# A change to a kernel

A Trainium2 kernel in raw Bass. Each change is traced through the code before it is run; then its result is given, and at the end why.

## The inputs

From the reference program:

~~~python
kernel_name = 'mk_gnn_preln_d2_gnn_r16_56b960'
~~~

The reference program's inputs, by name, type and shape:

~~~text
x: float32 [6250, 256]
src: int32 [100000]
dst: int32 [100000]
edge_weight1: float32 [100000, 1]
node_vec1: float32 [6250, 1]
L0_gnn_Wq: float32 [256, 256]
L0_gnn_bq: float32 [256]
L0_gnn_Wk: float32 [256, 256]
L0_gnn_bk: float32 [256]
L0_gnn_Wv: float32 [256, 256]
L0_gnn_bv: float32 [256]
L1_gnn_att_w1: float32 [513, 256]
L1_gnn_att_b1: float32 [256]
L1_gnn_att_w2: float32 [256, 1]
L1_gnn_att_b2: float32 [1]
L1_gnn_mlp_w1: float32 [256, 256]
L1_gnn_mlp_b1: float32 [256]
L1_gnn_mlp_w2: float32 [256, 256]
L1_gnn_mlp_b2: float32 [256]
~~~

## The kernel

This version passes the check below. Parts that the changes do not touch are left out, as marked.

~~~python
import itertools
import math
from contextlib import ExitStack
import concourse.bass as bass
from concourse import mybir
F32 = mybir.dt.float32
BF16 = mybir.dt.bfloat16
I32 = mybir.dt.int32
I16 = mybir.dt.int16
ALU = mybir.AluOpType
ACT = mybir.ActivationFunctionType
AX = mybir.AxisListType
P = 128
NODES, DIM, HEADS = 6250, 256, 8
DH = DIM // HEADS
EDGES = 100000
SPAN = 2
ROWS = P - 1
STRIPES = (slice(0, P - 16), slice(P - 16, ROWS))
NB = -(-NODES // ROWS)
NP_ = NB * ROWS
ET = -(-EDGES // (SPAN * P)) * SPAN
# ... lines 23 to 27 left out
AW = HEADS * HD
TW = DIM + 1
# ... lines 30 to 32 left out
FAR = 50.0
SCORE = 1.0 / math.sqrt(DH)
G = 8
class Links:
    def __init__(self, eng, sem, base=0):
        self.eng, self.sem, self.base, self.n = eng, sem, base, 0
    def mark(self, ins):
        ins.then_inc(self.sem, 1)
        self.n += 1
    def wait(self, back=0):
        self.eng.wait_ge(self.sem, self.base + (self.n - back))
class Mem:
    pass
class Stage(ExitStack):
# ... lines 47 to 53 left out
    def gather_sem(self, m, name):
        return m.ctx.enter_context(self.nc.semaphore(f"{self.tag}_{name}"))
# ... lines 56 to 100 left out
LOW, HIGH = 7, 17
# ... lines 102 to 108 left out
    b, last = t >> (level - LOW), (ET - 1) >> (level - LOW)
    return 1.0 if b % 2 == 1 or b == last else -1.0
def signs(nc, m):
    with Stage(nc, "signs") as ctx:
        lane_i = ctx.enter_context(nc.sbuf_tensor("signs_lane", [P, 1], I32))
        put, made = ctx.sem("put"), ctx.sem("made")
        with nc.Block() as block:
            @block.gpsimd
            def _(pool):
# ... lines 118 to 123 left out
                for level in LEVELS:
                    row, size = m.sign[:, level - LOW - 1, :], 1 << (level - LOW)
# ... lines 126 to 150 left out
def sort_edges(nc, m, tag, key_in, other_in, weighed, span, e):
    with Stage(nc, tag) as ctx:
        sb = lambda n, s, d: ctx.enter_context(nc.sbuf_tensor(f"{tag}_{n}", s, d))
        pb = lambda n, s: ctx.enter_context(nc.psum_tensor(f"{tag}_{n}", s, F32))
        sem = ctx.sem
        W = 2 if weighed else 1
        SC, N = steps_cols(span), steps_cols(span) * P * span * P
# ... lines 158 to 173 left out
        junk = sb("junk", [P, ET // span], F32)
        tile_i = sb("tile_i", [P, SC], I32)
        offT = sb("offT", [SC, P], I16)
        got = sb("got", [P, SC, span, W, P], I32)
# ... lines 178 to 189 left out
        rows = lambda ap: ap.rearrange("p (j e) -> p j e", e=P)
        flat = lambda t: t.rearrange("p b n -> p (b n)")
        with nc.Block() as block:
# ... lines 193 to 433 left out
            def _(pool):
# ... lines 435 to 437 left out
                for j in range(SC):
                    pool.indirect_dma_start(out=got[:, j].rearrange("p i w e -> p (i w e)"), out_offset=None,
                                            in_=e.rec.rearrange("(u i) w e -> u (i w e)", i=span),
                                            in_offset=bass.IndirectOffsetOnAxis(ap=tile_i[:, j:j + 1], axis=0)).then_inc(got_in, 16)
# ... lines 442 to 470 left out
        self.eng, self.ns, self.ln = eng, ns, ln
# ... lines 472 to 474 left out
    def ts(self, out, a, s1, s2, op0, op1=None):
        if op1 is None:
            self.do(self.ns.tensor_scalar(out, a, s1, None, op0))
        else:
            self.do(self.ns.tensor_scalar(out, a, s1, s2, op0, op1))
    def tt(self, out, a, b, op):
        self.do(self.ns.tensor_tensor(out, a, b, op))
    def recip(self, out, a):
        self.do(self.ns.reciprocal(out, a))
def node_stage(nc, m, tag, kind):
    with Stage(nc, tag) as ctx:
        sb = lambda n, s, d=F32: ctx.enter_context(nc.sbuf_tensor(f"{tag}_{n}", s, d))
        pb = lambda n, s: ctx.enter_context(nc.psum_tensor(f"{tag}_{n}", s, F32))
# ... lines 488 to 499 left out
        if mid:
            xt = [sb("xt", [P, RB, DIM])]
            xc = sb("xc", [P, RB, DIM])
            junk = sb("junk", [P, 2, DIM], BF16)
            zs = sb("zs", [P, 2, RB * HEADS])
            rowst = sb("rowst", [P, RB, XW])
        else:
# ... lines 507 to 514 left out
            junk = sb("junk", [P, 2, DIM], BF16)
# ... lines 516 to 518 left out
        w_in, blank, x_used, h_used, dv, ask, answer, turned, evac, hready, proj, proj_used, rows_ready, rows_out = (
# ... lines 520 to 530 left out
        with nc.Block() as block:
# ... lines 532 to 578 left out
            def _(dve):
# ... lines 580 to 595 left out
                def project(biases, outs):
                    dve.sem_inc(hready, 1)
                    for b in range(RB):
                        dve.wait_ge(proj, passes[0] * RB + b + 1)
                        for n, (bi, o) in enumerate(zip(biases, outs)):
                            bank = pj[:, (b % 2) * 2 + n // 2, (n % 2) * DIM:(n % 2 + 1) * DIM]
# ... lines 602 to 642 left out
                def mid_round(i):
                    x_new = xt[0]
                    area = m.acc_l0[:, i * RB * AW:(i + 1) * RB * AW]
# ... lines 646 to 802 left out
            def _(pe):
# ... lines 804 to 811 left out
                for tp in range(ROUNDS * PASSES):
# ... lines 813 to 816 left out
                    for b in range(RB):
# ... lines 818 to 820 left out
                        for slot, n in enumerate((0, 1, 2) if qkv else (0, 1) if mid else (tp % 2,)):
                            bank = pj[:, (b % 2) * 2 + slot // 2, (slot % 2) * DIM:(slot % 2 + 1) * DIM]
# ... lines 823 to 827 left out
def mid_stage(nc, m):
    with Stage(nc, "mid") as ctx:
        sb = lambda n, s, d=F32: ctx.enter_context(nc.sbuf_tensor(f"mid_{n}", s, d))
        pb = lambda n, s: ctx.enter_context(nc.psum_tensor(f"mid_{n}", s, F32))
# ... lines 832 to 838 left out
        ln_st = sb("ln", [P, 2, 5, RB])
        shares = sb("shares", [P, 2, RB])
        zs = sb("zs", [P, 2, RB * HEADS])
        junk, junk2 = sb("junk", [P, 2, DIM], BF16), sb("junk2", [P, 2, DIM], BF16)
# ... lines 843 to 854 left out
        exists = lambda g: 0 <= g < ROUNDS
        NEGM, VAR, ROOT, RSTD, SHIFT = range(5)
# ... lines 857 to 1095 left out
def fin_stage(nc, m):
    with Stage(nc, "fin") as ctx:
        sb = lambda n, s, d=F32: ctx.enter_context(nc.sbuf_tensor(f"fin_{n}", s, d))
        pb = lambda n, s: ctx.enter_context(nc.psum_tensor(f"fin_{n}", s, F32))
# ... lines 1100 to 1102 left out
        vec, rest = sb("vec", [3, 2 * DIM]), sb("rest", [3, 2 * DIM])
# ... lines 1104 to 1108 left out
        row = sb("row", [P, 8, NB])
        st = sb("st", [P, 12, NB])
        tmp = sb("tmp", [P, 10, RB])
        junk, junk_o, junk_y = (sb(n, [P, 2, DIM], BF16) for n in ("junk", "junk_o", "junk_y"))
# ... lines 1113 to 1127 left out
        LATE = 11
# ... lines 1129 to 1391 left out
    def __init__(self, eng, tag, off, top, most=G):
        self.eng, self.off, self.top = eng, off, top
# ... lines 1394 to 1402 left out
SG = G // SPAN
WSTEPS = P // HEADS
WG = WSTEPS // G
WINDOWS = SUPER * SPAN // WSTEPS
AGROUPS = WINDOWS * WG
RING = 5
LAG = WG + 1
BODY = RING * WG
AROUNDS = AGROUPS // BODY
assert ET % SPAN == 0 and WINDOWS * WSTEPS == SUPER * SPAN and AROUNDS * BODY == AGROUPS and WG == 2
class Turn:
    def __init__(self, i, h):
        self.i, self.h = i, h
        self.static = isinstance(i, int)
    def plus(self, d):
        q, h = divmod(self.h + d, BODY)
        return Turn(self.i + q if q else self.i, h)
    def exists(self):
        return not self.static or 0 <= self.n < AGROUPS
    @property
    def n(self):
        return self.i * BODY + self.h
    @property
    def window(self):
        return self.i * (BODY // WG) + self.h // WG
    @property
    def slot(self):
        return self.h % RING
    @property
    def wslot(self):
        return self.h // WG
    def turns(self, places):
        return self.i * (BODY // places) + self.h // places + 1
def each_turn(eng, period, extra):
    for h in range(BODY):
        period(Turn(0, h))
    with eng.Fori(1, AROUNDS - 1) as i:
        for h in range(BODY):
            period(Turn(i, h))
    for h in range(BODY):
        period(Turn(AROUNDS - 1, h))
    for h in range(extra):
        period(Turn(AROUNDS, h))
def attention(nc, m, edges):
    with Stage(nc, "at") as ctx:
        sb = lambda n, s, d=F32: ctx.enter_context(nc.sbuf_tensor(f"at_{n}", s, d))
        pb = lambda n, s: ctx.enter_context(nc.psum_tensor(f"at_{n}", s, F32))
        sem = ctx.sem
        SLOT = G * 2 * DIM
        spare = [m.big[:, n * SLOT:(n + 1) * SLOT] for n in range(3)] + [m.tab_c[:, n * SLOT:(n + 1) * SLOT] for n in range(2)]
# ... lines 1453 to 1455 left out
        COLS = BODY
        col = sb("col", [P, COLS, G, 2], I32)
        hot = sb("hot", [P, 2, G, P])
# ... lines 1459 to 1473 left out
        junk = sb("junk", [P, 2, WSTEPS])
# ... lines 1475 to 1479 left out
        col_in = [sem(f"col_in{h}") for h in range(COLS)]
        pen_in = [sem(f"pen_in{h}") for h in range(BODY // WG)]
        got = [ctx.gather_sem(m, f"got{h}") for h in range(RING)]
# ... lines 1483 to 1487 left out
        def window_of(t):
            if t.h % WG:
                return None
            w = t.plus(-WG)
            return w if w.exists() else None
        with nc.Block() as block:
            @block.sync
            def _(sp):
                sp.dma_start(off[:, :], edges.off[0:1, 0:SUPER]).then_inc(c_in, 16)
                sp.dma_start(blk[:, :], edges.blk[0:1, 0:1 + SUPER].to_broadcast([P, 1 + SUPER])).then_inc(c_in, 16)
                def fetch_col(t):
                    if not t.exists():
                        return
                    if t.plus(-COLS).exists():
                        sp.wait_ge(hot_in, t.plus(-COLS).n + 1)
                        sp.wait_ge(weighed, 2 * t.plus(-COLS).n + 2)
                    sp.dma_start(col[:, t.h, :, :], edges.cols[:, bass.ds(t.n * G, G), :]).then_inc(col_in[t.h], 16)
                def fetch(t):
# ... lines 1506 to 1509 left out
                    if t.h % WG == 0:
                        if t.plus(-BODY).exists():
                            sp.wait_ge(readied, t.plus(-BODY).window * 3 + 3)
                        sp.dma_start(pens[:, t.wslot, :],
                                     edges.pens[bass.ds(t.window * WSTEPS, WSTEPS), :].unsqueeze(1).to_broadcast([WSTEPS, HEADS, PEN])).then_inc(pen_in[t.wslot], 16)
                        sp.dma_start(breaks[:, t.wslot, :, :],
                                     edges.pens[bass.ds(t.window * WSTEPS, WSTEPS), P + 1:P + 3].unsqueeze(0).to_broadcast([HEADS, WSTEPS, 2])).then_inc(pen_in[t.wslot], 16)
# ... lines 1517 to 1520 left out
            def _(pool):
                def gather_rows(t):
                    pool.wait_ge(col_in[t.h], (t.i + 1) * 16)
                    pool.sem_inc(m.nothing, 1)
                    for k in range(G):
                        if k % (G // 2) == 0 and t.plus(-RING).exists():
                            pool.wait_ge(weighed, 2 * t.plus(-RING).n + 1 + k // (G // 2))
                            pool.sem_inc(m.nothing, 1)
                        pool.indirect_dma_start(out=ring[t.slot][:, k, :], out_offset=None, in_=m.d_qv,
                                                in_offset=bass.IndirectOffsetOnAxis(ap=col[:, t.h, k, 0:1], axis=0)).then_inc(got[t.slot], 16)
                each_turn(pool, gather_rows, 0)
            @block.tensor
            def _(pe):
                TE = nc.tensor
                pe.wait_ge(c_in, 32)
                pe.wait_ge(made, 7)
                starts = Starts(pe, "at_pe", off, (NB - 1) * AW, 2)
                def near(t, p):
# ... lines 1539 to 1543 left out
                    if p == 0:
                        pe.wait_ge(hotT_in, t.n + 1)
                    before = t.plus(-1)
                    if before.exists():
                        pe.wait_ge(mixed, before.n * SG + p + 1)
# ... lines 1549 to 1552 left out
                def sums(t, p):
                    if not t.exists():
                        return
                    if p == 0:
                        pe.wait_ge(hot_in, t.n + 1)
                        pe.wait_ge(z_in, t.n + 1)
# ... lines 1559 to 1568 left out
                    last.then_inc(out_in, 1)
                def chain(t, w, p):
                    n = w.window
                    if p == 0:
# ... lines 1573 to 1575 left out
                        TE.transpose(pT[:, 0:P], sc.rearrange("p k h -> p (k h)"), m.ident[:, :]).then_inc(t1_in, 1)
                    if p == 1:
# ... lines 1578 to 1580 left out
                        TE.matmul(ps[0:HEADS, 0:2 * WSTEPS], sel[:, :], ends.rearrange("p v k -> p (v k)"), start=True, stop=True).then_inc(m1_in, 1)
# ... lines 1582 to 1586 left out
                    if p == 3:
                        pe.wait_ge(cleared, n + 1)
                        TE.transpose(ps[:, P:2 * P], shifted[:, :], m.ident[:, :]).then_inc(t2_in, 1)
                        pe.wait_ge(readied, 3 * n + 3)
                        TE.matmul(ps[:, 2 * P:2 * P + HEADS], first[:, :], scale[:, :], start=True, stop=True).then_inc(m3_in, 1)
                def period(t):
                    w = window_of(t)
                    old = t.plus(-LAG - 1)
                    for p in range(SG):
                        sums(old, p)
                        near(t if p < 2 else t.plus(1), (p + 2) % SG)
                        if w:
                            chain(t, w, p)
                near(Turn(0, 0), 0)
                near(Turn(0, 0), 1)
                each_turn(pe, period, LAG + 1)
            @block.scalar
            def _(act):
                A = nc.scalar
                one = m.ones[:, 0:1]
                def hot_columns(t):
                    if not t.exists():
                        return
                    act.wait_ge(bc_in[t.h % 2], t.turns(2) * 16)
                    A.activation(hotT[:, t.h % 2, :], hotT[:, t.h % 2, :], ACT.Abs, bias=m.minus_lane[:, 0:1]).then_inc(far_cols, 1)
                    act.wait_ge(far_cols, t.n + 1)
                    A.activation(hotT[:, t.h % 2, :], hotT[:, t.h % 2, :], ACT.Relu, scale=-1.0, bias=one).then_inc(hotT_in, 1)
                def hot_rows(t):
                    if not t.exists():
                        return
                    act.wait_ge(col_in[t.h], (t.i + 1) * 16)
                    if t.plus(-2).exists():
                        act.wait_ge(out_in, t.plus(-2).n * SG + SG)
                    for k in range(G):
                        A.activation(hot[:, t.h % 2, k, :], m.ramp[:, :], ACT.Abs, scale=-1.0,
                                     bias=col[:, t.h, k, 1:2].bitcast(F32)).then_inc(far_rows, 1)
                    act.wait_ge(far_rows, t.n * G + G)
                    A.activation(hot[:, t.h % 2], hot[:, t.h % 2], ACT.Relu, scale=-1.0, bias=one).then_inc(hot_in, 1)
                def weights(w):
                    n = w.window
                    act.wait_ge(m3_in, n + 1)
                    act.wait_ge(t2_in, n + 1)
                    if w.plus(-BODY).exists():
                        act.wait_ge(weighed, 2 * (w.plus(-BODY).n + WG))
                    A.activation(pw[:, w.wslot].rearrange("p k h -> p (k h)"), ps[:, P:2 * P], ACT.Exp, scale=SCORE).then_inc(p_in, 1)
# ... lines 1632 to 1634 left out
                def weight_sums(t):
                    if not t.exists():
                        return
                    act.wait_ge(p_in, t.window + 1)
                    k0 = (t.h % WG) * G
                    A.copy(pv[:, t.h % 2, :, :, DH], pw[:, t.wslot, k0:k0 + G, :]).then_inc(z_in, 1)
                def period(t):
                    hot_columns(t.plus(1))
                    hot_rows(t.plus(-LAG))
                    weight_sums(t.plus(-LAG))
                    w = window_of(t)
                    if w:
                        weights(w)
                hot_columns(Turn(0, 0))
                each_turn(act, period, LAG + 1)
            @block.vector
            def _(dve):
                V = nc.vector
                halves = m.ident[:, :].rearrange("p (k h) -> p k h", h=HEADS)
                V.tensor_reduce(pick[:, :], halves, axis=AX.X, op=ALU.add).then_inc(made, 1)
                V.tensor_reduce(sel[:, :], halves.rearrange("p k h -> p h k"), axis=AX.X, op=ALU.add).then_inc(made, 1)
                V.tensor_copy(selT[:, :, :], m.ident[0:HEADS, 0:HEADS].unsqueeze(1).to_broadcast([HEADS, WSTEPS, HEADS])).then_inc(made, 1)
                V.memset(carry[:, :], -BIG).then_inc(made, 1)
                V.memset(m.area[:, 0:DIM], 0.0).then_inc(made, 1)
                V.memset(m.area.rearrange("p (b a) -> p b a", a=AW)[:, :, DIM:AW], 0.0).then_inc(made, 1)
                dve.wait_ge(c_in, 32)
                V.tensor_tensor(keep[:, :], blk[:, 1:1 + SUPER], blk[:, 0:SUPER], ALU.is_equal).then_inc(made, 1)
                dve.wait_ge(made, 7)
                starts = Starts(dve, "at_dve", off, (NB - 1) * AW, SG)
                HEAD0, TAIL0 = 0, WSTEPS + 2
                def weigh(t, half):
                    if not t.exists():
                        return
                    if half == 0:
                        dve.wait_ge(p_in, t.window + 1)
                        if t.plus(-2).exists():
                            dve.wait_ge(out_in, t.plus(-2).n * SG + SG)
                    k = slice(half * (G // 2), (half + 1) * (G // 2))
                    k0 = (t.h % WG) * G + half * (G // 2)
                    V.tensor_tensor(pv[:, t.h % 2, k, :, 0:DH], ring[t.slot][:, k, DIM:2 * DIM].rearrange("p k (h d) -> p k h d", d=DH),
                                    pw[:, t.wslot, k0:k0 + G // 2, :].unsqueeze(3).to_broadcast([P, G // 2, HEADS, DH]), ALU.mult).then_inc(weighed, 1)
                def rescale(t, at):
                    dve.wait_ge(fac_in, t.window + 1)
                    block_at = m.acc_l0[:, bass.ds(at, AW)].rearrange("p (h d) -> p h d", d=HD)
# ... lines 1679 to 1681 left out
                    dve.wait_ge(rescaled, t.window + 1)
                def mult(t, p):
                    if not t.exists():
                        return
                    if p == 0:
                        dve.wait_ge(got[t.slot], t.turns(RING) * (16 * G))
# ... lines 1688 to 1690 left out
                    V.tensor_tensor(prod[:, SPAN * p:SPAN * p + SPAN, :], ring[t.slot][:, SPAN * p:SPAN * p + SPAN, 0:DIM],
                                    kx[:, p, :].rearrange("p (a d) -> p a d", a=SPAN), ALU.mult).then_inc(mixed, 1)
                def score(t, half):
                    if not t.exists():
                        return
                    k = slice(half * (G // 2), (half + 1) * (G // 2))
                    k0 = (t.h % WG) * G + half * (G // 2)
                    dve.wait_ge(mixed, t.n * SG + (half + 1) * (SG // 2))
                    if t.h % WG == 0 and half == 0 and t.plus(-1).exists():
                        dve.wait_ge(t1_in, t.window)
                    V.tensor_reduce(sc[:, k0:k0 + G // 2, :].rearrange("p k h -> p (k h)"), prod[:, k, :].rearrange("p k (h d) -> p (k h) d", d=DH),
                                    axis=AX.X, op=ALU.add).then_inc(scored, 1)
                def add(t, p, at):
                    if not t.exists():
                        return
                    dve.wait_ge(out_in, t.n * SG + p + 1)
                    row = m.acc_l0[:, bass.ds(at[p], AW)]
                    if p or t.plus(-1).exists():
                        dve.wait_ge(summed, t.n * SG + p)
                    V.scalar_tensor_tensor(row, row, keep[:, bass.ds(t.n * SG + p, 1)], out[:, p % 2, 0:AW], ALU.mult, ALU.add).then_inc(summed, 1)
                def runs_alone(w):
                    n = w.window
                    pen = pens[:, w.wslot, :]
                    dve.wait_ge(pen_in[w.wslot], (w.i + 1) * 32)
# ... lines 1715 to 1718 left out
                    V.tensor_tensor(ends[:, :, :], pick[:, :].unsqueeze(1).to_broadcast([P, 2, WSTEPS]),
                                    bcast(runs.rearrange("p v e -> p (v e)")[:, P - 1:P + 1], WSTEPS), ALU.mult).then_inc(ended, 1)
                def carries(w):
                    n = w.window
# ... lines 1723 to 1725 left out
                    at = lambda v: ps[0:HEADS, v * WSTEPS:(v + 1) * WSTEPS]
                    V.tensor_tensor_scan(carry[:, HEAD0 + 1:HEAD0 + 1 + WSTEPS], breaks[:, w.wslot, :, 0], at(0), carry[:, HEAD0:HEAD0 + 1], ALU.add, ALU.max).then_inc(carried, 1)
                    V.tensor_tensor_scan(carry[:, TAIL0 - 1:TAIL0 - 1 + WSTEPS][:, ::-1], breaks[:, w.wslot, ::-1, 1], at(1)[:, ::-1], -BIG, ALU.add, ALU.max).then_inc(carried, 1)
                def maxima(w):
                    n = w.window
                    pen = pens[:, w.wslot, :]
                    dve.wait_ge(m2_in, n + 1)
                    for v in range(2):
                        V.tensor_tensor_reduce(out=junk[:, v, :], in0=ps[:, (4 + v) * WSTEPS:(5 + v) * WSTEPS], in1=pick[:, :], scale=1.0, scalar=0.0,
# ... lines 1735 to 1743 left out
                    V.tensor_tensor(shifted[:, :], pT[:, 0:P], top[:, :], ALU.subtract).then_inc(cleared, 1)
                    V.scalar_tensor_tensor(drop[:, :], carry[:, HEAD0:HEAD0 + 1], pen[0:HEADS, 0:1], top[0:HEADS, 0:1], ALU.add, ALU.subtract).then_inc(readied, 1)
                    dve.wait_ge(readied, 3 * n + 2)
                    V.tensor_scalar(scale[:, :], m.ident[0:HEADS, 0:HEADS], drop[:, 0:1], None, ALU.mult).then_inc(readied, 1)
                    V.tensor_copy(carry[:, HEAD0:HEAD0 + 1], carry[:, HEAD0 + WSTEPS:HEAD0 + WSTEPS + 1]).then_inc(taken, 1)
                def period(t):
                    w = window_of(t)
                    ready, old = t.plus(-LAG), t.plus(-LAG - 1)
                    at = None
                    if old.exists():
                        starts.fetch(old.n * SG, SG)
                        at = starts.values(0, SG)
                    for p in range(SG):
                        mult(t, p)
                        if p == 0 and old.exists() and old.h % WG == 0:
                            rescale(old, at[0])
                        add(old, p, at)
# ... lines 1761 to 1766 left out
                each_turn(dve, period, LAG + 1)
class PoolSmall(Small):
    def __init__(self, m, eng, ns, ln):
        super().__init__(eng, ns, ln)
        self.m = m
    def do(self, ins):
        self.ln.mark(ins)
        self.ln.wait()
        self.eng.sem_inc(self.m.nothing, 1)
XB = DIM + 2
XW = XB + DIM
def messages(nc, m, edges):
    with Stage(nc, "ms") as ctx:
# ... lines 1780 to 1802 stand in the diff
        hot = sb("hot", [P, G, P])
        blk = hot.rearrange("p k n -> p (k n)")[:, 0:1 + SUPER]
        keep = sb("keep", [P, SUPER])
        col = sb("col", [P, BODY, G, 3], I32)
        nb2 = sb("nb2", [P, 1])
        junk = sb("junk", [P, 2, DIM], BF16)
        near_a = pb("near_a", [P, 4, 512])
        near_c = pb("near_c", [P, 2, 512])
# ... lines 1811 to 1820 stand in the diff
                return None
            w = t.plus(-WG)
            return w if w.exists() else None
# ... lines 1824 to 1829 stand in the diff
                sp.dma_start(off, edges.off[0:1, 0:SUPER]).then_inc(c_in, 16)
                sp.dma_start(blk, edges.blk[0:1, 0:1 + SUPER].to_broadcast([P, 1 + SUPER])).then_inc(c_in, 16)
                sp.dma_start(r_aw2, m.in_aw2.rearrange("n o -> o n").to_broadcast([P, DIM])).then_inc(c_in, 16)
                sp.dma_start(nb2[:, :], m.in_ab2.unsqueeze(0).to_broadcast([P, 1])).then_inc(c_in, 16)
                sp.dma_start(m.tab_c[ROWS:P].rearrange("o (b d) -> o b d", d=TW)[:, :, 0:DIM],
                             m.in_aw1[2 * DIM:2 * DIM + 1, :].unsqueeze(1).to_broadcast([1, NB, DIM])).then_inc(c_in, 16)
                def fetch_col(t):
                    if not t.exists():
                        return
                    old = t.plus(-BODY)
                    if old.exists():
# ... lines 1841 to 1854 stand in the diff
                GP = nc.gpsimd
                PER = 10
# ... lines 1857 to 1909 stand in the diff
            def _(pe):
                TE = nc.tensor
                pe.wait_ge(c_in, 80)
                starts = Starts(pe, "ms_pe", off, (NB - 1) * TW, 2)
                def near(t, p):
                    if not t.exists():
                        return
                    if p % 2 == 0:
                        starts.fetch(t.n * SG + p, 2)
                    at = starts.values(p % 2, 1)[0]
                    if p == 0:
                        pe.wait_ge(hotT_in, t.n + 1)
                        pe.wait_ge(bc_in[t.h % 2], t.turns(2) * 48)
                    before, q = pair_before(t, p, 2)
                    if before.exists():
                        pe.wait_ge(apart, before.n * SG + q + 1)
                        if p % 2:
# ... lines 1927 to 1940 stand in the diff
                    if not t.exists():
                        return
                    if p == 0:
                        pe.wait_ge(a_in, WG * t.window + WG)
                    pe.wait_ge(weighted, t.n * G + SPAN * p + SPAN)
                    before, q = pair_before(t, p, 2)
                    if before.exists():
# ... lines 1948 to 1977 stand in the diff
                        return
                    act.wait_ge(apart, t.n * SG + p + 1)
                    for k in range(SPAN):
                        n = t.n * G + SPAN * p + k
# ... lines 1982 to 1988 stand in the diff
                    act.wait_ge(ab_in, n + 1)
                    AC.activation(R, R, ACT.Sqrt).then_inc(root_in, 1)
# ... lines 1991 to 1996 stand in the diff
                    AC.activation(LN, Z, ACT.Ln, bias=one).then_inc(ln_in, 1)
                def period(t):
                    w = window_of(t)
                    silu(t, 0)
                    squares(t, 0)
                    silu(t, 1)
                    if w:
                        chain(w)
                    squares(t, 1)
                    silu(t, 2)
                    squares(t, 2)
                    silu(t, 3)
                    squares(t, 3)
                each_turn(act, period, WG)
            @block.vector
            def _(dve):
                V = nc.vector
                dve.wait_ge(c_in, 80)
                V.tensor_tensor(keep[:, :], blk[:, 1:1 + SUPER], blk[:, 0:SUPER], ALU.is_equal).then_inc(made, 1)
                V.tensor_scalar(nb2[:, :], nb2[:, :], -1.0, None, ALU.mult).then_inc(made, 1)
                V.memset(m.acc_l1[:, 0:TW], 0.0).then_inc(made, 1)
                dve.wait_ge(made, 3)
                starts = Starts(dve, "ms_dve", off, (NB - 1) * TW, SG)
                PER = 13
# ... lines 2021 to 2034 stand in the diff
                        return
                    part = hotT[0:ROWS, t.h % 2, :]
                    dve.wait_ge(bc_in[t.h % 2], t.turns(2) * 48)
                    V.tensor_scalar(part, part, m.lane[0:ROWS, 0:1], None, ALU.is_equal).then_inc(hotT_in, 1)
                def hot_rows(t, p):
                    if not t.exists():
                        return
                    if p == 0:
                        dve.wait_ge(c_ready, t.window + 1)
                    if t.plus(-1).exists():
                        dve.wait_ge(out_in, t.plus(-1).n * SG + p + 1)
                    for k in (SPAN * p, SPAN * p + 1):
                        at = (t.h % WG) * G + k
                        V.tensor_scalar(hot[:, k, :], m.ramp[:, :], col[:, t.h, k, 1:2].bitcast(F32), cs[:, t.wslot, at:at + 1],
                                        ALU.is_equal, ALU.mult).then_inc(weighted, 1)
                def attention_sums(t, p):
                    if not t.exists():
                        return
# ... lines 2053 to 2059 stand in the diff
                    if not t.exists():
                        return
                    n = t.n * SG + p
                    dve.wait_ge(out_in, n + 1)
                    row = m.acc_l1[:, bass.ds(at, TW)]
                    if p or t.plus(-1).exists():
                        dve.wait_ge(summed, n)
                    V.scalar_tensor_tensor(row, row, keep[:, bass.ds(n, 1)], out[:, p % 2, 0:TW], ALU.mult, ALU.add).then_inc(summed, 1)
                def angles(w):
# ... lines 2069 to 2082 stand in the diff
                    for rows, k in groups:
                        ln.mark(V.tensor_tensor(E[:, k], DD[:, k], rows[:, :, DIM], ALU.subtract))
                    ln.wait()
                    ln.mark(V.tensor_scalar(T, E, 0.5, 1.0 + EPS, ALU.mult, ALU.max))
                    ln.wait()
                    ln.mark(V.tensor_scalar(A, T, 1.0, None, ALU.subtract))
                    ln.wait()
                    V.scalar_tensor_tensor(R, T, 1.0, A, ALU.add, ALU.mult).then_inc(ab_in, 1)
                    ln.mark(V.scalar_tensor_tensor(U, A, 2.0, own, ALU.add, ALU.mult))
                    ln.wait()
                    ln.mark(V.tensor_tensor(U, U, E, ALU.add))
                    ln.wait()
                    ln.mark(V.tensor_tensor(U, U, A, ALU.mult))
                    ln.wait()
                    ln.mark(V.tensor_tensor(NN, U, DD, ALU.add))
                    ln.wait()
                    V.tensor_scalar(NN, NN, EPS, None, ALU.max).then_inc(nn_in, 1)
                    assert ln.n == PER, (ln.n, PER)
                def radii(w):
                    dve.wait_ge(root_in, 2 * w.window + 2)
                    V.tensor_tensor(Z, A, R, ALU.add).then_inc(z_in, 1)
                def shares(w):
                    n = w.window
                    dve.wait_ge(norm_in, n + 1)
                    dve.wait_ge(ex_in, n + 1)
                    V.scalar_tensor_tensor(DEN, EX, 1.0, NN, ALU.add, ALU.mult).then_inc(rden_in, 1)
# ... lines 2109 to 2115 stand in the diff
                        if p == 0 and w:
                            angles(w)
                        if p == 1:
                            hot_columns(t.plus(1))
                        done, q = pair_before(old, p, 2)
                        if done.exists():
                            add(done, q, starts.values(q, 1)[0])
                        if p == 1 and old.exists():
                            starts.fetch(old.n * SG, SG)
                        hot_rows(old, p)
                        if w and p == 1:
                            radii(w)
# ... lines 2128 to 2134 stand in the diff
_OUTS = [((NODES, DIM), "float32")]
def program(nc, ins, out):
    m = Mem()
    (m.in_x, m.in_src, m.in_dst, m.in_w, m.in_wq, m.in_bq, m.in_wk, m.in_bk, m.in_wv, m.in_bv, m.in_aw1, m.in_ab1,
     m.in_aw2, m.in_ab2, m.in_mw1, m.in_mb1, m.in_mw2, m.in_mb2) = ins
    m.out = out
    with ExitStack() as ctx:
        sb = lambda n, s, d=F32: ctx.enter_context(nc.sbuf_tensor(n, s, d))
        m.ctx = ctx
        dr = lambda n, s, d=F32: nc.dram_tensor(n, s, d).ap()
        m.ramp, m.lane = sb("ramp", [P, P]), sb("lane", [P, 1])
        m.step_no = sb("step_no", [P, SCOL])
        m.minus, m.minus_lane = sb("minus", [P, 1]), sb("minus_lane", [P, 1])
        m.ones, m.ident, m.neg_ln2 = sb("ones", [P, P]), sb("ident", [P, P]), sb("neg_ln2", [P, 1])
        m.nothing = ctx.enter_context(nc.semaphore("nothing"))
        m.d_qv, m.d_x1, m.d_xr = dr("d_qv", (NP_, 2 * DIM)), dr("d_x1", (NP_, DIM)), dr("d_xr", (NP_, XW))
        by_dst, by_src = Mem(), Mem()
        with ExitStack() as early:
# ... lines 2153 to 2156 left out
            for tag, e, key, other, weighed, span, stride in (("by_dst", by_dst, m.in_dst, m.in_src, False, SPAN, AW),
                                                              ("by_src", by_src, m.in_src, m.in_dst, True, SPAN, TW)):
# ... lines 2159 to 2169 left out
        TAB, AREA = NB * TW, (NB + 1) * AW
        m.big = sb("big", [P, TAB + TW + AREA + TAB])
        m.acc_l1, m.tab_a = m.big[:, 0:TAB], m.big[:, TW:TW + TAB]
        m.area = m.big[:, TW + TAB:TW + TAB + AREA]
        m.acc_l0, m.keys = m.area[:, 0:NB * AW], m.area[:, AW:AREA]
        m.kept_h0, m.kept_mink = m.area[:, AREA - 2 * NB:AREA - NB], m.area[:, AREA - NB:AREA]
        m.tab_c = m.big[:, TW + TAB + AREA:TW + TAB + AREA + TAB]
# ... lines 2177 to 2205 left out
~~~

## The check

Each version is built for the chip and then run in the instruction-level simulator with its race detector on. The run must end, and the outputs must be finite and agree with the reference within bounds. A version can fail by a data race, a semaphore race, a deadlock, NaN or inf, wrong values, a read of memory that it has not written, or a refusal by the build. The simulator fills memory that was never written with NaN and refuses most reads of bytes that still belong to an earlier tile. The race detector takes semaphore waits and drains, with what follows from them, as order. Queue order serves between TensorE's matmuls and transposes, except in the row-tile case below; on another engine it does not order a compute instruction's write after an earlier compute instruction's read, whatever the distance. It also counts as data races, when nothing orders them, two engines on one PSUM bank and 32-partition quadrant, reads included; two matmuls from different row tiles of one tiling mode into one bank and quadrant; and two Pool instructions in which different Q7 cores both read or both write the same 16 partitions, the cores being counted from each operand's start partition. A wait on an engine's compute instruction covers its earlier compute instructions. Most reads of SBUF or PSUM bytes last written under another tensor's name are refused, padding included.

## Change 1, to the kernel above

~~~diff
--- before.py
+++ after.py
@@ -1780,23 +1780,23 @@
         sb = lambda n, s, d=F32: ctx.enter_context(nc.sbuf_tensor(f"ms_{n}", s, d))
         pb = lambda n, s: ctx.enter_context(nc.psum_tensor(f"ms_{n}", s, F32))
         sem = ctx.sem
-        SLOT = G * XW
-        IN_AREA = 3
-        more = sb("more", [P, (RING - IN_AREA) * SLOT])
-        spare = [m.area[:, n * SLOT:(n + 1) * SLOT] for n in range(IN_AREA)] + [more[:, n * SLOT:(n + 1) * SLOT] for n in range(RING - IN_AREA)]
-        far = [t.rearrange("p (k c) -> p k c", c=XW) for t in spare]
-        rest = [IN_AREA * SLOT]
+        PAIRS, DSLOT, LATE = 10, G * TW, WG + 2
+        far = m.area[:, 0:PAIRS * SPAN * XW].rearrange("p (k c) -> p k c", c=XW)
+        rest = [PAIRS * SPAN * XW]
+        more = sb("more", [P, (RING - 1) * DSLOT])
         def rest_of_area(n):
             rest[0] += n
             assert rest[0] <= m.area.shape[1] - 2 * NB
             return m.area[:, rest[0] - n:rest[0]]
+        apart_rows = [rest_of_area(DSLOT)] + [more[:, n * DSLOT:(n + 1) * DSLOT] for n in range(RING - 1)]
+        dd = [t.rearrange("p (k c) -> p k c", c=TW) for t in apart_rows]
         WSLOTS = BODY // WG
         r_aw2 = rest_of_area(DIM)
-        given = rest_of_area(2 * WSLOTS * WSTEPS).rearrange("p (v w k) -> p v w k", v=2, w=WSLOTS)
+        given = rest_of_area(3 * WSLOTS * WSTEPS).rearrange("p (v w k) -> p v w k", v=3, w=WSLOTS)
         cs = rest_of_area(WSLOTS * WSTEPS).rearrange("p (w k) -> p w k", w=WSLOTS)
         work = rest_of_area(13 * WSTEPS).rearrange("p (v k) -> p v k", k=WSTEPS)
         off = rest_of_area(SUPER // 2)[0:1].bitcast(I16)
-        SQ, AL = (given[:, v] for v in range(2))
+        SQ, AL, FARM = (given[:, v] for v in range(3))
         DD, Q, E, A, R, ROOT, U, NN, EX, Z, LN, S, OWN = (work[:, v, :] for v in range(13))
         T, DEN, FLAG = Q, DD, U
         hotT = sb("hotT", [P, 2, G * P])
@@ -1811,10 +1811,10 @@
         out = pb("out", [P, 2, 512])
         bc_in = [sem(f"bc_in{h}") for h in range(2)]
         col_in = [sem(f"col_in{h}") for h in range(BODY)]
-        got = [ctx.gather_sem(m, f"got{h}") for h in range(RING)]
-        (c_in, made, hotT_in, near_in, apart, squared, v_in, silu_in, al_in, dv, ab_in, root_in, nn_in, norm_in, ex_in, z_in, ln_in,
+        got = [ctx.gather_sem(m, f"got{h}") for h in range(PAIRS)]
+        (c_in, made, hotT_in, near_in, apart, copied, squared, v_in, silu_in, al_in, dv, ab_in, root_in, nn_in, norm_in, ex_in, z_in, ln_in,
          rden_in, a_in, pl, c_ready, weighted, out_in, summed) = (sem(n) for n in (
-             "c_in", "made", "hotT_in", "near_in", "apart", "squared", "v_in", "silu_in", "al_in", "dve", "ab_in", "root_in", "nn_in",
+             "c_in", "made", "hotT_in", "near_in", "apart", "copied", "squared", "v_in", "silu_in", "al_in", "dve", "ab_in", "root_in", "nn_in",
              "norm_in", "ex_in", "z_in", "ln_in", "rden_in", "a_in", "pool", "c_ready", "weighted", "out_in", "summed"))
         def window_of(t):
             if t.h % WG:
@@ -1824,6 +1824,14 @@
         def pair_before(t, p, back):
             q, r = divmod(p - back, SG)
             return t.plus(q), r
+        def far_slot(t, p):
+            return (t.h * SG + p) % PAIRS
+        def far_rows(t, p):
+            s = far_slot(t, p)
+            return far[:, SPAN * s:SPAN * s + SPAN]
+        def got_rows(eng, t, p):
+            uses = t.i * (BODY * SG // PAIRS) + (t.h * SG + p) // PAIRS + 1
+            eng.wait_ge(got[far_slot(t, p)], uses * (16 * SPAN))
         with nc.Block() as block:
             @block.sync
             def _(sp):
@@ -1841,14 +1849,14 @@
                         sp.wait_ge(weighted, old.n * G + G)
                     sp.dma_start(col[:, t.h, :, :], edges.cols[:, bass.ds(t.n * G, G), :]).then_inc(col_in[t.h], 16)
                 def fetch(t):
-                    fetch_col(t.plus(2))
+                    fetch_col(t.plus(4))
                     if t.plus(-2).exists():
                         sp.wait_ge(near_in, t.plus(-2).n * SG + SG)
                     for rows in STRIPES:
                         sp.dma_start(hotT[rows, t.h % 2, :], edges.lk[:, bass.ds(t.n * (G * P), G * P)].to_broadcast([rows.stop - rows.start, G * P])).then_inc(bc_in[t.h % 2], 16)
                     sp.dma_start(hotT[ROWS:P, t.h % 2, :], edges.w[0:1, bass.ds(t.n * (G * P), G * P)]).then_inc(bc_in[t.h % 2], 16)
-                fetch_col(Turn(0, 0))
-                fetch_col(Turn(0, 1))
+                for h in range(4):
+                    fetch_col(Turn(0, h))
                 each_turn(sp, fetch, 0)
             @block.gpsimd
             def _(pool):
@@ -1857,53 +1865,70 @@
                 def reach(sem, value):
                     pool.wait_ge(sem, value)
                     pool.sem_inc(m.nothing, 1)
+                def gather(t, p, k):
+                    if not t.exists():
+                        return
+                    if k == 0:
+                        if p == 0:
+                            reach(col_in[t.h], (t.i + 1) * 16)
+                        before, q = pair_before(t, p, PAIRS)
+                        if before.exists():
+                            reach(al_in, before.n * G + SPAN * q + SPAN)
+                    pool.indirect_dma_start(out=far_rows(t, p)[:, k, :], out_offset=None, in_=m.d_xr,
+                                            in_offset=bass.IndirectOffsetOnAxis(ap=col[:, t.h, SPAN * p + k, 0:1], axis=0)).then_inc(got[far_slot(t, p)], 16)
                 def gather_pair(t, p):
-                    if not t.exists():
-                        return
-                    if p == 0:
-                        reach(col_in[t.h], (t.i + 1) * 16)
-                    if t.plus(-RING).exists():
-                        reach(out_in, t.plus(-RING).n * SG + p + 1)
-                    for k in (SPAN * p, SPAN * p + 1):
-                        pool.indirect_dma_start(out=far[t.slot][:, k, :], out_offset=None, in_=m.d_xr,
-                                                in_offset=bass.IndirectOffsetOnAxis(ap=col[:, t.h, k, 0:1], axis=0)).then_inc(got[t.slot], 16)
-                def place_a(w):
-                    reach(nn_in, w.window + 1)
-                    for t in (w, w.plus(1)):
-                        k0 = (t.h % WG) * G
-                        GP.tensor_copy(far[t.slot][:, :, DIM], A[:, k0:k0 + G]).then_inc(a_in, 1)
-                def finish(w):
+                    gather(t, p, 0)
+                    gather(t, p, 1)
+                def finish_and_gather(w, t):
                     n = w.window
-                    sm = PoolSmall(m, pool, GP, Links(pool, pl, n * PER))
+                    two, three = t.plus(2), t.plus(3)
+                    ln = Links(pool, pl, n * PER)
+                    def settle():
+                        ln.wait()
+                        pool.sem_inc(m.nothing, 1)
                     reach(root_in, 2 * n + 2)
-                    sm.ts(FLAG, A, 0.01, None, ALU.is_lt)
-                    sm.ts(S, A, 3.0 / 160, -1.0 / 12, ALU.mult, ALU.add)
-                    sm.tt(S, S, A, ALU.mult)
-                    sm.ts(S, S, 1.0, None, ALU.add)
-                    sm.tt(S, S, ROOT, ALU.mult)
+                    reach(nn_in, n + 1)
+                    ln.mark(GP.tensor_scalar(FLAG, A, 0.01, None, ALU.is_lt))
+                    ln.mark(GP.tensor_scalar(S, A, 3.0 / 160, -1.0 / 12, ALU.mult, ALU.add))
+                    gather(two, 2, 0)
+                    settle()
+                    ln.mark(GP.tensor_tensor(S, S, A, ALU.mult))
+                    gather(two, 2, 1)
+                    settle()
+                    ln.mark(GP.tensor_scalar(S, S, 1.0, None, ALU.add))
+                    gather(two, 3, 0)
+                    settle()
+                    ln.mark(GP.tensor_tensor(S, S, ROOT, ALU.mult))
+                    gather(two, 3, 1)
+                    settle()
                     reach(ln_in, n + 1)
-                    sm.tt(S, S, LN, ALU.subtract)
-                    sm.tt(S, S, FLAG, ALU.mult)
-                    sm.tt(S, S, LN, ALU.add)
-                    sm.ts(S, S, math.sqrt(FAR), None, ALU.min)
+                    ln.mark(GP.tensor_tensor(S, S, LN, ALU.subtract))
+                    gather(three, 0, 0)
+                    settle()
+                    ln.mark(GP.tensor_tensor(S, S, FLAG, ALU.mult))
                     reach(rden_in, 2 * n + 2)
-                    sm.tt(S, S, DEN, ALU.mult)
-                    assert sm.ln.n == PER, sm.ln.n
+                    ln.mark(GP.tensor_tensor(DEN.rearrange("p (t k) -> p t k", k=G), DEN.rearrange("p (t k) -> p t k", k=G),
+                                             col[:, w.h:w.h + WG, :, 2].bitcast(F32), ALU.mult))
+                    gather(three, 0, 1)
+                    settle()
+                    ln.mark(GP.tensor_tensor(S, S, LN, ALU.add))
+                    settle()
+                    ln.mark(GP.tensor_scalar(S, S, math.sqrt(FAR), None, ALU.min))
+                    settle()
+                    assert ln.n == PER, ln.n
                     if w.plus(-BODY).exists():
                         reach(weighted, (w.plus(-BODY).n + WG) * G)
-                    GP.tensor_tensor(cs[:, w.wslot, :].rearrange("p (t k) -> p t k", k=G), S.rearrange("p (t k) -> p t k", k=G),
-                                     col[:, w.h:w.h + WG, :, 2].bitcast(F32), ALU.mult).then_inc(c_ready, 1)
+                    GP.tensor_tensor(cs[:, w.wslot, :], S, DEN, ALU.mult).then_inc(c_ready, 1)
                 def period(t):
                     w = window_of(t)
-                    gather_pair(t.plus(1), 3)
-                    gather_pair(t.plus(2), 0)
-                    if w:
-                        place_a(w)
                     gather_pair(t.plus(2), 1)
                     if w:
-                        finish(w)
-                    gather_pair(t.plus(2), 2)
-                for n in range(2 * SG - 1):
+                        finish_and_gather(w, t)
+                    else:
+                        gather_pair(t.plus(2), 2)
+                        gather_pair(t.plus(2), 3)
+                        gather_pair(t.plus(3), 0)
+                for n in range(2 * SG + 1):
                     gather_pair(Turn(0, n // SG), n % SG)
                 each_turn(pool, period, WG)
             @block.tensor
@@ -1927,14 +1952,14 @@
                             pe.wait_ge(silu_in, before.n * SG + q + 1)
                         else:
                             pe.wait_ge(v_in, before.n * (SG // 2) + q // 2 + 1)
-                    if p == 1:
-                        pe.wait_ge(got[t.slot], t.turns(RING) * (16 * G))
+                    if p % 2:
+                        got_rows(pe, t, p)
                     for k in range(SPAN):
                         rows = hotT[:, t.h % 2, (SPAN * p + k) * P:(SPAN * p + k + 1) * P]
                         TE.matmul(near_a[:, (SPAN * p + k) % 4, 0:TW], rows, m.tab_a[:, bass.ds(at, TW)], start=True, stop=True)
                         last = TE.matmul(near_c[:, p % 2, k * DIM:(k + 1) * DIM], rows, m.tab_c[:, bass.ds(at, DIM)], start=True, stop=p % 2 == 0)
                         if p % 2:
-                            last = TE.matmul(near_c[:, p % 2, k * DIM:(k + 1) * DIM], m.ident[:, :], far[t.slot][:, SPAN * p + k, XB:XW],
+                            last = TE.matmul(near_c[:, p % 2, k * DIM:(k + 1) * DIM], m.ident[:, :], far_rows(t, p)[:, k, XB:XW],
                                              start=False, stop=True)
                     last.then_inc(near_in, 1)
                 def sums(t, p):
@@ -1948,30 +1973,35 @@
                         pe.wait_ge(summed, before.n * SG + q + 1)
                     for k in range(SPAN):
                         j = SPAN * p + k
-                        last = TE.matmul(out[:, p % 2, 0:TW], hot[:, j, :], far[t.slot][:, j, 0:TW], start=(k == 0), stop=(k == SPAN - 1))
+                        last = TE.matmul(out[:, p % 2, 0:TW], hot[:, j, :], dd[t.slot][:, j, 0:TW], start=(k == 0), stop=(k == SPAN - 1))
                     last.then_inc(out_in, 1)
                 def period(t):
-                    old = t.plus(-LAG)
+                    old = t.plus(-LATE)
                     for p in range(SG):
                         sums(*pair_before(old, p, 1))
                         near(t if p < 2 else t.plus(1), (p + 2) % SG)
                 near(Turn(0, 0), 0)
                 near(Turn(0, 0), 1)
-                each_turn(pe, period, LAG + 1)
+                each_turn(pe, period, LATE + 1)
             @block.scalar
             def _(act):
                 AC = nc.scalar
                 one = m.ones[:, 0:1]
                 act.wait_ge(made, 2)
+                def keep_node_term(t, p):
+                    k0 = (t.h % WG) * G + SPAN * p
+                    AC.copy(FARM[:, t.wslot, k0:k0 + SPAN], far_rows(t, p)[:, :, DIM + 1]).then_inc(copied, 1)
                 def silu(t, p):
                     if not t.exists():
                         return
-                    rows = far[t.slot][:, SPAN * p:SPAN * p + SPAN, XB:XW]
+                    rows = far_rows(t, p)[:, :, XB:XW]
                     if p % 2:
                         act.wait_ge(near_in, t.n * SG + p + 1)
+                        keep_node_term(t, p)
                         AC.activation(rows, near_c[:, p % 2, :].rearrange("p (k d) -> p k d", d=DIM), ACT.Silu).then_inc(silu_in, 1)
                     else:
                         act.wait_ge(v_in, t.n * (SG // 2) + p // 2 + 1)
+                        keep_node_term(t, p)
                         AC.activation(rows, rows, ACT.Silu).then_inc(silu_in, 1)
                 def squares(t, p):
                     if not t.exists():
@@ -1982,7 +2012,7 @@
                         if p or t.plus(-1).exists():
                             act.wait_ge(squared, n - 1)
                         at = (t.h % WG) * G + SPAN * p + k
-                        AC.activation(junk[:, k, 1:DIM], far[t.slot][:, SPAN * p + k, 1:DIM], ACT.Square,
+                        AC.activation(junk[:, k, 1:DIM], dd[t.slot][:, SPAN * p + k, 1:DIM], ACT.Square,
                                       accum_out=SQ[:, t.wslot, at:at + 1]).then_inc(squared, 1)
                 def chain(w):
                     n = w.window
@@ -1991,6 +2021,8 @@
                     AC.activation(ROOT, A, ACT.Sqrt, scale=2.0).then_inc(root_in, 1)
                     act.wait_ge(nn_in, n + 1)
                     AC.activation(NN, NN, ACT.Sqrt).then_inc(norm_in, 1)
+                    for t in (w, w.plus(1)):
+                        AC.copy(dd[t.slot][:, :, DIM], A[:, (t.h % WG) * G:(t.h % WG) * G + G]).then_inc(a_in, 1)
                     act.wait_ge(al_in, (w.n + WG) * G)
                     AC.activation(EX, AL[:, w.wslot, :], ACT.Exp, scale=-1.0, bias=nb2[:, 0:1]).then_inc(ex_in, 1)
                     act.wait_ge(z_in, n + 1)
@@ -2021,14 +2053,12 @@
                 def differences(t, p):
                     if not t.exists():
                         return
-                    if p == 0:
-                        dve.wait_ge(got[t.slot], t.turns(RING) * (16 * G))
+                    got_rows(dve, t, p)
                     dve.wait_ge(near_in, t.n * SG + p + 1)
                     bank = SPAN * (p % 2)
-                    near = far[t.slot][:, SPAN * p:SPAN * p + SPAN, 0:TW]
-                    V.tensor_tensor(near, near, near_a[:, bank:bank + SPAN, 0:TW], ALU.add).then_inc(apart, 1)
+                    V.tensor_tensor(dd[t.slot][:, SPAN * p:SPAN * p + SPAN, :], far_rows(t, p)[:, :, 0:TW], near_a[:, bank:bank + SPAN, 0:TW], ALU.add).then_inc(apart, 1)
                     if p % 2 == 0:
-                        rows = far[t.slot][:, SPAN * p:SPAN * p + SPAN, XB:XW]
+                        rows = far_rows(t, p)[:, :, XB:XW]
                         V.tensor_tensor(rows, rows, near_c[:, p % 2, :].rearrange("p (k d) -> p k d", d=DIM), ALU.add).then_inc(v_in, 1)
                 def hot_columns(t):
                     if not t.exists():
@@ -2053,7 +2083,7 @@
                     dve.wait_ge(silu_in, t.n * SG + p + 1)
                     k0 = (t.h % WG) * G + SPAN * p
                     for k in range(SPAN):
-                        row = far[t.slot][:, SPAN * p + k, XB:XW]
+                        row = far_rows(t, p)[:, k, XB:XW]
                         V.tensor_tensor_reduce(out=row, in0=row, in1=r_aw2, scale=1.0, scalar=0.0, op0=ALU.mult, op1=ALU.add,
                                                accum_out=AL[:, t.wslot, k0 + k:k0 + k + 1]).then_inc(al_in, 1)
                 def add(t, p, at):
@@ -2069,14 +2099,15 @@
                     n = w.window
                     ln = Links(dve, dv, n * PER)
                     sq, own = SQ[:, w.wslot, :], OWN
-                    groups = [(far[t.slot], slice((t.h % WG) * G, (t.h % WG) * G + G)) for t in (w, w.plus(1))]
+                    groups = [(dd[t.slot], slice((t.h % WG) * G, (t.h % WG) * G + G)) for t in (w, w.plus(1))]
                     dve.wait_ge(squared, (w.n + WG) * G)
+                    dve.wait_ge(copied, (w.n + WG) * SG)
                     if w.plus(-WG).exists():
                         dve.wait_ge(c_ready, n)
                         dve.wait_ge(a_in, WG * n)
                     for rows, k in groups:
                         ln.mark(V.tensor_tensor(Q[:, k], rows[:, :, 0], rows[:, :, 0], ALU.mult))
-                        ln.mark(V.tensor_tensor(own[:, k], rows[:, :, DIM], rows[:, :, DIM + 1], ALU.subtract))
+                        ln.mark(V.tensor_tensor(own[:, k], rows[:, :, DIM], FARM[:, w.wslot, k], ALU.subtract))
                     ln.wait()
                     ln.mark(V.tensor_tensor(DD, sq, Q, ALU.subtract))
                     ln.wait()
@@ -2109,7 +2140,7 @@
                     dve.wait_ge(rden_in, 2 * n + 1)
                     V.reciprocal(DEN, DEN).then_inc(rden_in, 1)
                 def period(t):
-                    w, old = window_of(t), t.plus(-LAG)
+                    w, old = window_of(t), t.plus(-LATE)
                     for p in range(SG):
                         differences(t, p)
                         attention_sums(*pair_before(t, p, 1))
@@ -2128,7 +2159,7 @@
                         if w and p == 2:
                             shares(w)
                 hot_columns(Turn(0, 0))
-                each_turn(dve, period, LAG + 1)
+                each_turn(dve, period, LATE + 1)
 _INS = ["x", "src", "dst", "edge_weight1", "L0_gnn_Wq", "L0_gnn_bq", "L0_gnn_Wk", "L0_gnn_bk", "L0_gnn_Wv", "L0_gnn_bv",
         "L1_gnn_att_w1", "L1_gnn_att_b1", "L1_gnn_att_w2", "L1_gnn_att_b2", "L1_gnn_mlp_w1", "L1_gnn_mlp_b1",
         "L1_gnn_mlp_w2", "L1_gnn_mlp_b2"]
~~~

### Trace

1. Hunks in order.
- Buffers: `far` becomes 10 pair slots in `m.area`; `dd` is 5 slots of G*TW, one in the area and four in `more`; `given` gains `FARM`.
- Semaphores: `got` goes from 5 to 10, and `copied` is new. Helpers `far_slot`, `far_rows` and `got_rows` are added.
- SP: `fetch_col` runs 4 turns ahead, was 2.
- Pool: gathers wait on `al_in` and interleave with the finishing arithmetic; `place_a` goes; `DEN` is multiplied by the weight.
- PE: `got_rows` on odd p; `sums` reads `dd`; delay LATE.
- ACT: `keep_node_term` copies; `squares` reads `dd`; `chain` writes A into `dd`.
- DVE: `differences` writes `dd`; `angles` reads `dd` and `FARM`; `old` uses LATE.

2. Space. WG=2, SG=4, BODY=10, LATE=4, TW=257, XW=514. NB=50. With HD=DH+1=33 (its line is left out, but `pv[..., DH]` fits it), AW=264 and AREA=51*264=13464. New use: 10*2*514=10280, +2056=12336, +256=12592, +240=12832, +80=12912, +208=13120, +SUPER/2. SUPER is a multiple of 40 and must cover 391 steps; at 400 the sum is 13320, below 13464-100=13364. SUPER's own line is left out. `more` was 2*8*514=8224 columns and is now 4*2056=8224, so SBUF does not grow. Six more semaphores are asked for here; the printed stage lists stay far below 256.

3. Pair ring arithmetic. BODY*SG=40 is divisible by 10, so a slot does not depend on `t.i`. Turn(0,2), p=2 is pair 10: slot 0, uses 0+1+1=2, wait 64. Each pair adds 2*16=32. Turn(i,0), p=0: slot 0, uses 4i+1; pair 40i is indeed use 4i+1. Correct.

4. Gather coverage. The prologue does n=0..8: turns 0 and 1, and (2,0). Period t does (t+2,1), (t+2,2), (t+2,3), (t+3,0), in both branches, each once. Last turns: `exists()` drops static n≥AGROUPS. `pair_before(t,p,10)` gives p=0→(t-3,2), 1→(t-3,3), 2→(t-2,0), 3→(t-2,1). Pair 9 has no predecessor; pair 10 waits on pair 0.

5. Can a gather overwrite a slot still in use? It waits for `al_in` at n*G+2q+2, both reductions of the pair ten earlier. DVE issues those after `differences` of that pair and after `silu_in`. ACT's copy of column 257 precedes the silu, and PE's odd read precedes `near_in`, which ACT awaits. A wait on an engine's compute instruction covers its earlier compute instructions, so every reader and writer is behind it.

6. Can `got` be met by a mixture? The Trainium skill's DMA page warns about two DMAs in flight sharing a semaphore. Here both belong to one pair and the wait asks for the full 32. The next use starts only after `al_in`, behind the waits of DVE and, for odd p, of PE. No other increment can satisfy it.

7. Who covers ACT's read of far column 257? Even p: `v_in` comes from DVE after `got_rows(dve,t,p)`. Odd p: `near_in` comes from PE after `got_rows(pe,t,p)`. The silu writes 258 onward, disjoint from 257. `FARM` reader: `angles(w)` waits `copied` ≥ (w.n+2)*4; one copy per pair makes exactly 4 per turn. At period t that means turns through t-1, already issued by ACT. Reuse of its slot is ten turns later, behind a newer `v_in`, which DVE issues long after the old `angles`.

8. WAR on `dd`, the place where the old wait `out_in` of t-RING was removed with the gather. `differences(t,p)` writes slot h%5, last read by `sums(t-5,p)`. Does anything on DVE wait for that? The preceding sub-period's `add` handles pair 4(t-4)+(p-1)-2 = 4(t-5)+p+1 and waits `out_in` one past that. First trip t=5, p=0: period 4, p=3 added pair 1, waiting `out_in`≥2, while pair 0 is needed. Middle trip t=20, p=2: added pair 63, needed pair 62. Last turn is the same formula. It holds by one pair.
The other users of the slot are `squares`, `angles` and the ACT copy of A. They precede `a_in`, which PE awaits before `sums`, so the same `out_in` orders them, DVE's own earlier reads included.

9. RAW on `dd`. `squares` awaits `apart`. `angles` awaits `squared`, which follows ACT's wait on `apart`, so the same-engine read has a semaphore chain. ACT's write of column DIM comes after `nn_in`, behind both reads of that column in `angles`. PE awaits `a_in` at 2*window+2; ACT adds two per window. A is next overwritten after `a_in`≥2n and `c_ready`≥n.

10. Pool arithmetic. Marks: FLAG, S, S*A, +1, *ROOT, -LN, *FLAG, DEN, +LN, min = 10 = PER. Every dependent S step has a `settle()`. FLAG overlays U, so `nn_in` is needed, and it is reached. DEN is multiplied after `rden_in` 2n+2; its region is rewritten by `angles` only after `c_ready`. Both operands are SBUF, all start at partition 0, so each Q7 core keeps its own partitions. The product min(S)*(1/den)*weight is the former one up to rounding.

11. `col`. SP at t refills the slot of t-6 after `weighted` (t-6)*8+8. `weighted` follows `c_ready`, which covers the Pool reads of the weight column, and the gathers fed it. Columns 0 to 3 are loaded first; the prologue needs 0 to 2, and period t needs t+3, loaded at SP period t-1.

12. Does interleaving close a cycle? At even t, Pool in `finish_and_gather(w=t-2)` needs `al_in` for (t,0), (t,1), (t,2): DVE period t, p=1, 2, 3. Those need gathers of turn t (Pool period t-2, or the prologue) and `c_ready` of the window of t-4, finished at Pool period t-2. The window being finished is first needed at DVE period t+2. `radii` at p=1 needs `root_in` from ACT's `chain`, after silu(t,1), available from PE. `ln_in` needs `z_in` from p=1; `rden_in` comes at p=2. SP at t needs `weighted` of t-6, DVE period t-2, before DVE period t-1 wants `hotT` of t. PE's near(t+1,1) in period t needs (t+1,1), gathered first in Pool period t-1, waiting only on attention_sums(t-1-1,3). No cycle.

13. Tails. DVE adds pair 4(t-4)+p-2; the last, 4A-1, falls at t=A+4, p=1. PE's sums 4(t-4)+p-1 ends at t=A+4, p=0. Five extra turns cover both. Pool and ACT finish the last window at t=A, within WG extra.

14. Weighing. No fault was found. The riskiest new access is DVE's write to `dd[t.slot]`; the `out_in` wait in the previous sub-period's `add` closes it. What remains uncertain is left-out constants such as SUPER. The forecast is a pass.

Verdict before the run: it passes the check (chance of passing: 88 in 100).

### Result

The version passed the check. It also gave the right result on a Trainium2 chip.

## Why change 1 passed

A near version failed with a data race:

~~~text
RaceCondition: Single-core race (core 0)
WRITE(big) without proper synchronization with prior op READ(big) which is DVE instruction #4241, but this WRITE is only synchronized with DVE instructions through #4237.
Prior Instruction I-21898 : DVE TensorTensor wait:S[ms_dve]>=12 out=[dt.float32@big_set+26131:[[39421, 128], [1, 16]]] in=[dt.float32@big_set+26115:[[39421, 128], [1, 16]], dt.float32@big_set+26019:[[39421, 128], [1, 16]]] op=AluOpType.add  update:S[ms_dve]++1
[cut]
~~~

From that version to this one:

~~~diff
--- before.py
+++ after.py
@@ -1888,4 +1888,5 @@
                         pool.sem_inc(m.nothing, 1)
                     reach(root_in, 2 * n + 2)
+                    reach(nn_in, n + 1)
                     ln.mark(GP.tensor_scalar(FLAG, A, 0.01, None, ALU.is_lt))
                     ln.mark(GP.tensor_scalar(S, A, 3.0 / 160, -1.0 / 12, ALU.mult, ALU.add))
~~~

The easiest place to break was Pool's first write in `finish_and_gather`: `FLAG`, which shares bytes with `U` (`T, DEN, FLAG = Q, DD, U`). `reach(root_in, 2 * n + 2)` does not cover DVE's use of `U`. ACT takes both roots after `ab_in`, and `angles` goes on using `U` after that increment.

The old `place_a` ran before `finish` and held `reach(nn_in, w.window + 1)`. The change removes `place_a`, and the added `reach(nn_in, n + 1)` restores that order. `nn_in` comes from the `max` on `NN`, a compute instruction after the last read of `U`, and by the check's rule a wait on it covers the engine's earlier compute instructions.

The near version lacks only this line. Its message names the read. Inputs 26115 and 26019 lie 96 apart, six 16-column slots, and the output is at 26131. That is `V.tensor_tensor(NN, U, DD, ALU.add)`, DVE #4241. The write is covered only through #4237, which fits the instruction carrying `ab_in`, four before #4241. The write itself is not named; likely it is `FLAG`, Pool's first write to those bytes. The rule, that a write needs a semaphore path from another engine's earlier read, comes from the check and the message.

The trace in hindsight. The forecast was right. Step 10 decided it: "FLAG overlays U, so `nn_in` is needed, and it is reached". Step 14 instead ranked the `dd` write as riskiest; recounting step 8 gives the same one-pair margin (pair 63 awaited, 62 needed), so that closure stands.

Step 12 has one false detail: "gathers of turn t (Pool period t-2, or the prologue)". For the even t of that step, pair (t,0) is gathered at the odd Pool period t-3, by `gather_pair(t.plus(3), 0)` in the `else` branch; only pairs 1 to 3 come at t-2. The absence of a cycle is unaffected.

Step 2 rested on left-out lines for HD and SUPER. The message supports the value of AW: the row of 39421 equals 2*12850+257+13464. It also confirms the layout, since 26019-13107=12912 is where `work` begins. It does not show SUPER. The run settles the doubts about space and deadlock.

To carry over. When a removed helper held a semaphore wait and its neighbour on the same engine stays, check which later writes to aliased scratch relied on that wait, and whether the remaining waits come from an instruction after the last read of those bytes.
